# A change to a kernel

A Trainium2 kernel in raw Bass. Each change is traced through the code before it is run; then its result is given, and at the end why.

## The inputs

From the reference program:

~~~python
kernel_name = 'mk_adj_preln_d1_adj_r2_3eb7bd'
_drawn_inputs = setup_inputs
def setup_inputs(seed: int=0):
    np.random.seed(seed)
    _w = jnp.asarray
    def _rec_inputs():
        import jax
        import jax.numpy as jnp
        _gk = jax.random.key(seed)
        x = -0.0002928 + 1 * jax.random.normal(jax.random.fold_in(_gk, 1), (4096, 256), jnp.float32)
        _w = (1.0 + jnp.arange(4096, dtype=jnp.float32)) ** (-0.5)
        _w = _w / _w.mean()
        _pij = jnp.clip(0.000976562 * _w[:, None] * _w[None, :], 0.0, 1.0)
        _a = jax.random.uniform(jax.random.fold_in(_gk, 2), (4096, 4096)) < _pij
        adj = _a.astype(jnp.int32)
        return (x, adj)
    x, adj = _rec_inputs()
    def _L0_gnn_setup():
        import jax, jax.numpy as jnp
        import numpy as np
        N, D_IN, D_OUT = (4096, 256, 256)
        key = jax.random.key(seed)
        ks = jax.random.split(key, 8)
        scale_in = 1.0 / np.sqrt(D_IN)
        scale_cat = 1.0 / np.sqrt(2 * D_OUT)
        return {'x': jax.random.normal(ks[0], (N, D_IN), dtype=jnp.float32), 'adj': jax.random.randint(ks[1], (N, N), 0, 2, dtype=jnp.int32), 'W_self': jax.random.uniform(ks[2], (D_IN, D_OUT), jnp.float32, -scale_in, scale_in), 'b_self': jax.random.uniform(ks[3], (D_OUT,), jnp.float32, -scale_in, scale_in), 'W_nb': jax.random.uniform(ks[4], (D_IN, D_OUT), jnp.float32, -scale_in, scale_in), 'b_nb': jax.random.uniform(ks[5], (D_OUT,), jnp.float32, -scale_in, scale_in), 'W_comb': jax.random.uniform(ks[6], (2 * D_OUT, D_OUT), jnp.float32, -scale_cat, scale_cat), 'b_comb': jax.random.uniform(ks[7], (D_OUT,), jnp.float32, -scale_cat, scale_cat)}
    _L0_gnn_all = _L0_gnn_setup()
    _L0_gnn_in = {k: v for k, v in _L0_gnn_all.items() if k in ('W_self', 'b_self', 'W_nb', 'b_nb', 'W_comb', 'b_comb')}
    del _L0_gnn_all
    return {'x': x, 'adj': adj, 'L0_gnn_W_self': _L0_gnn_in['W_self'], 'L0_gnn_b_self': _L0_gnn_in['b_self'], 'L0_gnn_W_nb': _L0_gnn_in['W_nb'], 'L0_gnn_b_nb': _L0_gnn_in['b_nb'], 'L0_gnn_W_comb': _L0_gnn_in['W_comb'], 'L0_gnn_b_comb': _L0_gnn_in['b_comb']}
def setup_inputs(seed=0):
    import zlib
    import numpy as np
    out = dict(_drawn_inputs(seed))
    spreads = {}
    factors = {'L0_gnn_b_self': 5.977, 'L0_gnn_b_nb': 5.284, 'L0_gnn_b_comb': 3.14}
    for name, (base, spread) in spreads.items():
        noise = np.random.default_rng([zlib.crc32(name.encode()), seed]).standard_normal(out[name].shape)
        drawn = base * np.exp(spread * noise) if base else spread * noise
        out[name] = jnp.asarray(drawn.astype(out[name].dtype))
    for name, factor in factors.items():
        out[name] = (out[name] * factor).astype(out[name].dtype)
    return out
~~~

## The kernel

This version passes the check below. Parts that the changes do not touch are left out, as marked.

~~~python
from contextlib import ExitStack
import concourse.bass as bass
from concourse import mybir
ALU = mybir.AluOpType
ACT = mybir.ActivationFunctionType
F32 = mybir.dt.float32
F16 = mybir.dt.float16
I32 = mybir.dt.int32
P = 128
EPS = 1e-5
LIMIT = 256.0
MAGNITUDE = 0x7FFFFFFF
EXPONENT = 0x7F800000
# ... lines 14 to 20 stand in the diff
HALF = COLS // 2
WIDTHS = (HALF, COLS, COLS, COLS, HALF)
# ... lines 23 to 26 left out
LAST = (3, 11, 19, 27, 31)
UNITS = 32
# ... lines 29 to 35 stand in the diff
RING = 3
# ... lines 37 to 40 left out
QUARTERS = ((1, 1), (0, 0), (1, 0), (0, 1))
def block_of(u):
    return max(b for b in range(BLOCKS) if FIRST[b] <= u)
def gnn_kernel(nc, x_nat, x_turned, x_t, adj_t, w_near, w_own, out):
    D = 256
    KC = D // P
    rows_dram = nc.dram_tensor("rows_dram", (3, 32, P), F32, kind="Internal").ap()
    rd_dram = nc.dram_tensor("rd_dram", (BLOCKS, 2 * COLS), F32, kind="Internal").ap()
    with ExitStack() as ctx:
        def sb(name, shape, dt):
            return ctx.enter_context(nc.sbuf_tensor(name, shape, dt))
        def psum(name):
            return ctx.enter_context(nc.psum_tensor(name, [P, COLS], F32))
        def sem(name):
            return ctx.enter_context(nc.semaphore(name))
        xs = sb("xs", [P, GROUPS, 1024], F32)
# ... lines 57 to 59 left out
        parts = sb("parts", [P, 2, 8, 2, P], F32)
        h_t = sb("h_t", [P, 2, KC, COLS], F32)
        counts = sb("counts", [P, 2, COLS], F16)
# ... lines 63 to 86 stand in the diff
        steep_bias = sb("steep_bias", [P, 1], F32)
# ... lines 88 to 92 left out
        bias = sb("bias", [P, KC], F32)
        unscale_col = sb("unscale_col", [P, 1], F32)
        deg = sb("deg", [P, 8], F32)
# ... lines 96 to 104 stand in the diff
        b_comb_cols = own_w[:, 1028:1030]
        abs_wn = stage[:, 2304:2816].rearrange("p (c n) -> p c n", c=KC)
        share_left = stage[:, 2816:2944]
        share = stage[:, 2944:3072]
        unscale = stage[:, 3072:3200]
        rescale = stage[:, 3200:3328]
# ... lines 111 to 113 left out
        x_rows = [xs[:, g, :] for g in range(LATE)] + [raw_half(1 + (g - LATE) // 2, (g - LATE) % 2)
                                                       for g in range(LATE, GROUPS)]
# ... lines 116 to 121 stand in the diff
        x_wide = late[:, 0:2048].rearrange("p (h e n) -> p h e n", h=2, e=2)
        comb_wide = late[:, 2048:4096].rearrange("p (q n) -> p q n", q=4)
# ... lines 124 to 141 left out
        ps_wn, ps_ws, ps_colsum, ps_cols = bank[0], bank[1], bank[2], bank[3]
        def turn_bank(n):
            return bank[4 + n % 4]
        def z_bank(g, side):
            return turn_bank(6 * g + 2 + side) if g < LATE else bank[4 + side]
        def s_bank(g, half):
            if g in (0, 2):
                return bank[g + half]
            return turn_bank(6 * g + 6 + half) if g < LATE else bank[6 + half]
# ... lines 151 to 158 left out
        x_landed = [sem(f"x_landed{g}") for g in range(GROUPS)]
        turned_landed = [sem(f"turned_landed{g}") for g in range(GROUPS)]
        late_cleared = sem("late_cleared")
        columns_ready = sem("columns_ready")
        rows_ready = sem("rows_ready")
# ... lines 164 to 179 stand in the diff
        xt_last_landed = sem("xt_last_landed")
# ... lines 181 to 206 left out
        wn_ready = sem("wn_ready")
# ... lines 208 to 222 stand in the diff
        ht_ready = sem("ht_ready")
# ... lines 224 to 229 stand in the diff
        t_ready = sem("t_ready")
# ... lines 231 to 262 left out
        def _(sp):
            def load_x(g):
                sp.dma_start(x_rows[g], x_nat[g]).then_inc(x_landed[g], 16)
            def load_turned(g):
                sp.dma_start(xs[:, g, :], x_turned[g - LATE]).then_inc(turned_landed[g], 16)
            def load_raw(step):
# ... lines 269 to 278 stand in the diff
            load_x(6)
            load_x(7)
            load_turned(4)
            sp.wait_ge(moments_ready, 5)
            load_raw(1)
            load_turned(5)
            sp.wait_ge(moments_ready, 7)
            load_raw(2)
            load_turned(6)
            sp.wait_ge(moments_ready, 8)
# ... lines 289 to 292 left out
            for b in (BLOCKS - 2, BLOCKS - 1):
                for k, (side, half) in enumerate(QUARTERS):
                    sp.wait_ge(out_ready, 4 * b + k + 1)
                    sp.dma_start(out[:, half, side, x_cols(b)], x_out(b)[:, half, side, :]).then_inc(stored_last, 16)
# ... lines 297 to 372 stand in the diff
                i, slot = mean_place(g)
                pool.dma_start(mean_wide[:, (g - LATE) % 2, :],
                               rows_dram[i, 4 * slot:4 * slot + 4].rearrange("(o q) n -> o (q n)", o=1)
                               .broadcast_to([P, COLS])).then_inc(mean_landed[g], 16)
            def spread_rstd(i, first_g, n):
                slot = rstd_slot(first_g)
                batch, row = rstd_place(first_g)
# ... lines 380 to 385 stand in the diff
            nc.gpsimd.memset(half_neg[:], -0.5).then_inc(half_neg_ready, 1)
# ... lines 387 to 390 left out
            nc.gpsimd.memset(first[:], 0.0).then_inc(first_zero, 1)
# ... lines 392 to 420 stand in the diff
                c = n // P
# ... lines 422 to 429 left out
                if b < BLOCKS - 2:
                    for k, (side, half) in enumerate(QUARTERS):
                        pool.wait_ge(out_ready, 4 * b + k + 1)
                        pool.dma_start(out[:, half, side, x_cols(b)], x_out(b)[:, half, side, :]).then_inc(stored, 16)
# ... lines 434 to 436 left out
        def _(act):
            def normalise(g):
# ... lines 439 to 451 stand in the diff
                        nc.scalar.copy(parts[:, g % 2, o:o + 2, :, :],
                                       z_bank(g, side)[:, :].rearrange("p (s h n) -> p h s n", s=2, h=2)
                                       ).then_inc(z_ready, 1)
                    else:
                        for s in range(2):
                            q = 2 * side + s
                            last = nc.scalar.activation(parts[:, g % 2, o:o + 2, s, :],
                                                        z_bank(g, side)[:, s * D:(s + 1) * D]
                                                        .rearrange("p (h n) -> p h n", h=2), ACT.Identity,
                                                        bias=zero_col[:, 0:1], scale=rstd[:, g, q:q + 1])
                        last.then_inc(z_ready, 1)
# ... lines 463 to 465 left out
            def store_rows(i, n):
                act.wait_ge(rows_ready, i + 1)
                for k in range(4):
                    act.dma_start(rows_dram[i, 0:n, 32 * k:32 * (k + 1)],
                                  rows[32 * k:32 * k + n, i, :]).then_inc(rows_stored[i], 16)
# ... lines 471 to 473 left out
            def take_s(g, half):
                act.wait_ge(s_in_psum, 2 * g + half + 1)
                nc.scalar.copy(xs[:, g, half * COLS:(half + 1) * COLS], s_bank(g, half)[:, :]).then_inc(s_ready, 1)
            def convert(step):
# ... lines 478 to 484 left out
                nc.scalar.activation(mask[:, u % RING, A11:A22 + 1, s * COLS:(s + 1) * COLS],
                                     raw[:, step % RAWS, :].rearrange("p (q n) -> p q n", q=4), ACT.Sigmoid,
                                     bias=steep_bias[:], scale=2 * STEEP).then_inc(converted, 1)
# ... lines 488 to 495 left out
            nc.scalar.activation(abs_wn.rearrange("p c n -> p (c n)"), ps_wn[:, :], ACT.Abs).then_inc(abs_ready, 1)
            nc.scalar.copy(wn_first.rearrange("p c n -> p (c n)"), ps_wn[:, :]).then_inc(wn_first_ready, 1)
            normalise(0)
# ... lines 499 to 507 stand in the diff
            take_high(0)
            take_s(1, 0)
            take_s(1, 1)
# ... lines 511 to 513 left out
            for g in range(2, GROUPS):
# ... lines 515 to 518 left out
                if g < LATE:
                    take_s(g, 0)
# ... lines 521 to 527 stand in the diff
            convert(9)
# ... lines 529 to 544 left out
            for c in range(4):
                last = nc.scalar.activation(spread[:, c * P:(c + 1) * P], ident[:], ACT.Relu, bias=zero_col[:, 0:1],
                                            scale=rdeg[:, c:c + 1])
            last.then_inc(diag_ready, 1)
# ... lines 549 to 553 left out
        def _(dve):
            def take_moments(g):
                dve.wait_ge(x_landed[g], 16)
# ... lines 557 to 588 stand in the diff
                mean = columns[:, i, 0:end_g - first_g, :]
# ... lines 590 to 608 stand in the diff
                h = h_of(g)
                nc.vector.tensor_tensor(h, h, mean_wide[:, (g - LATE) % 2, :].rearrange("p (c n) -> p c n", c=1)
                                        .broadcast_to([P, KC, COLS]), ALU.add).then_inc(mean_added, 1)
            def take_s(g):
                dve.wait_ge(rstd_landed[(g - LATE) // 2], 16)
                dve.wait_ge(s_in_psum, 2 * g + 2)
# ... lines 615 to 620 stand in the diff
                    nc.vector.tensor_copy(h_t[:, g % 2, c, :], turn_bank(6 * g - 2 + c)[:, :]).then_inc(ht_ready, 1)
            def take_ht_first(side):
                dve.wait_ge(ht_in_psum, side + 1)
                nc.vector.tensor_copy(h_t[:, 0, :, side * D:(side + 1) * D].rearrange("p c (q n) -> p c q n", q=2),
                                      turn_bank(side)[:, :].rearrange("p (q c n) -> p c q n", q=2, c=KC)
                                      ).then_inc(ht_ready, 1)
# ... lines 627 to 636 stand in the diff
                nc.vector.tensor_tensor(f[:, T1], f[:, B12], f[:, B11], ALU.subtract).then_inc(t1_ready, 1)
                nc.vector.tensor_tensor(f[:, T3], f[:, B22], f[:, B12], ALU.subtract)
                dve.wait_ge(t1_ready, g + 1)
                nc.vector.tensor_tensor(f[:, T2], f[:, B22], f[:, T1], ALU.subtract).then_inc(t2_ready, 1)
                dve.wait_ge(t2_ready, g + 1)
                nc.vector.tensor_tensor(f[:, T4], f[:, B21], f[:, T2], ALU.subtract).then_inc(t_ready, 1)
            def take_low(g):
                dve.wait_ge(high_ready, g + 1)
                t = slice(2 * g, 2 * g + 2)
                nc.vector.tensor_tensor(ops[:, :, t, 1, :], parts[:, g % 2, 0:7, :, :], ops[:, :, t, 0, :],
                                        ALU.subtract).then_inc(low_ready, 1)
            def a_side(u):
# ... lines 649 to 658 left out
                target = counts if first_of_block else counts_pair
# ... lines 660 to 728 left out
            def finish(b, k):
                side, half = QUARTERS[k]
                target = x_out(b)[:, half, side, :]
# ... lines 732 to 736 left out
                nc.vector.scalar_tensor_tensor(out=target, in0=quarter(b, side, half), scalar=0.0, in1=target,
                                               op0=ALU.max, op1=ALU.add).then_inc(out_ready, 1)
# ... lines 739 to 745 stand in the diff
                                    ALU.mult, ALU.max).then_inc(left_ready, 1)
            dve.wait_ge(left_ready, 1)
            nc.vector.scalar_tensor_tensor(out=share, in0=ps_colsum[:, P:D], scalar=1.0 / LIMIT, in1=share_left,
                                           op0=ALU.mult, op1=ALU.max).then_inc(share_ready, 1)
# ... lines 750 to 752 left out
            dve.wait_ge(unscale_ready, 1)
# ... lines 754 to 777 stand in the diff
            b_side(1)
            take_moments(6)
            take_moments(7)
            means(1, LATER, GROUPS)
            take_low(0)
            take_mean(3)
# ... lines 784 to 798 stand in the diff
                for b in range(BLOCKS - 1):
# ... lines 800 to 821 left out
            nc.vector.tensor_tensor(comb(b, 4), comb(b, 5), comb(b, 2), ALU.add).then_inc(c22_ready, 1)
            for k in range(4):
                add_self(b, k)
# ... lines 825 to 830 stand in the diff
                                            start=(m == 0), stop=(m == KC - 1))
                return last
            def transpose_first(side):
                for s in range(2):
                    k = 2 * s + side
                    pe.wait_ge(h_ready, 2 * side + s + 1)
                    for c in range(KC):
                        last = nc.tensor.transpose(turn_bank(side)[:, (2 * s + c) * P:(2 * s + c + 1) * P],
                                                   xs[:, 0, k * D + c * P:k * D + (c + 1) * P], ident[:])
                last.then_inc(ht_in_psum, 1)
            def transpose_h(g):
                pe.wait_ge(h_ready, 4 * g + 4)
                for c in range(KC):
# ... lines 844 to 851 stand in the diff
                            q = 2 * side + s
                            last = nc.tensor.transpose(turn_bank(n)[:, q * P:(q + 1) * P],
                                                       xs[:, g, k * D + c * P:k * D + (c + 1) * P], ident[:])
                    last.then_inc(ht_in_psum, 1)
            def make_z(g):
                w = wn_first if g == 0 else wn
                for side in range(2):
                    if g < LATE:
                        pe.wait_ge(ht_ready, side + 1 if g == 0 else 2 * g + 2)
# ... lines 861 to 867 stand in the diff
                        q = 2 * side + s
                        for c in range(KC):
                            last = nc.tensor.matmul(z_bank(g, side)[:, s * D:(s + 1) * D],
                                                    h_of(g)[:, c, q * P:(q + 1) * P], w[:, c, :],
                                                    start=(c == 0), stop=(c == KC - 1))
                    last.then_inc(z_in_psum, 1)
            def make_s(g, half):
                if g == 1:
                    pe.wait_ge(z_ready, 2 * g + half + 1)
                elif g == 2:
                    pe.wait_ge(cols_ready, 2)
# ... lines 879 to 885 stand in the diff
                last.then_inc(s_in_psum, 1)
            def bias_column(half):
                for c in range(2 * KC):
                    wc = wc_own if c < KC else wc_near
                    nc.tensor.matmul(ps_cols[:, half:half + 1], wc[:, c % KC, half * P:(half + 1) * P],
                                     b_cols[:, c:c + 1], start=(c == 0), stop=(c == 2 * KC - 1))
# ... lines 892 to 898 stand in the diff
                for p, slot, o in PRODUCTS:
                    if e == 0 and p in (P6, P7, P5, P3):
                        pe.wait_ge({P6: s2_ready, P7: s3_ready, P5: s1_ready, P3: s4_ready}[p], u + 1)
                    for s in range(2):
                        for part in range(2):
                            left = e * COLS + s * HALF
                            last = nc.tensor.matmul(product_out(0, p), ops[:, o, 2 * g + s, part, :],
# ... lines 906 to 938 left out
            def degrees(b):
# ... lines 940 to 944 left out
                for side in range(2):
                    for c in range(n):
                        sources = [(kind, s) for kind in ((0,) if side else (0, 1)) for s in range(COLS // WIDTHS[b])]
                        for i, (kind, s) in enumerate(sources):
                            left = s * WIDTHS[b]
                            if b == BLOCKS - 1:
                                rows = slice(left + c * P, left + (c + 1) * P)
                            else:
                                rows = slice(left + c, left + WIDTHS[b], n)
                            last = nc.tensor.matmul(misc[:, n * side + c:n * side + c + 1],
                                                    counts[:, kind, rows], ones_column[:],
                                                    start=(i == 0), stop=(i == len(sources) - 1))
                last.then_inc(deg_summed, 1)
# ... lines 958 to 966 stand in the diff
            pe.wait_ge(abs_ready, 1)
            for c in range(KC):
                last = nc.tensor.matmul(ps_colsum[:, 0:D], ones[:], abs_wn[:, c, :], start=(c == 0), stop=(c == KC - 1))
            last.then_inc(colsum_ready, 1)
# ... lines 971 to 981 stand in the diff
            pe.wait_ge(first_ready, 1)
# ... lines 983 to 992 left out
                    sum_group(g - LAG)
# ... lines 994 to 1000 stand in the diff
            def begin(u, p, taken, taken_first):
# ... lines 1002 to 1059 left out
def kernel(x, adj, L0_gnn_W_self, L0_gnn_b_self, L0_gnn_W_nb, L0_gnn_b_nb, L0_gnn_W_comb, L0_gnn_b_comb):
# ... lines 1061 to 1064 left out
    N, D = x.shape
    KC = D // P
# ... lines 1067 to 1078 left out
    columns = [np.asarray(b).reshape(KC, P).T for b in (L0_gnn_b_self, L0_gnn_b_nb)]
    def rows(w):
        return np.asarray(w).reshape(KC, P, D).transpose(1, 0, 2).reshape(P, KC * D)
    w_comb = np.asarray(L0_gnn_W_comb)
    arrays = {
        "x_nat": x_nat,
# ... lines 1085 to 1091 stand in the diff
    arrays = {name: np.ascontiguousarray(a) for name, a in arrays.items()}
# ... lines 1093 to 1099 left out
~~~

## The check

Each version is built for the chip and then run in the instruction-level simulator with its race detector on. The run must end, and the outputs must be finite and agree with the reference within bounds. A version can fail by a data race, a semaphore race, a deadlock, NaN or inf, wrong values, a read of memory that it has not written, or a refusal by the build. The simulator fills memory that was never written with NaN and refuses most reads of bytes that still belong to an earlier tile.

## Change 1, to the kernel above

~~~diff
--- before.py
+++ after.py
@@ -14,7 +14,7 @@
 INVERSE = 254 << 23
 TINY = 1e-30
 STEEP = 32.0
-WARM_UP = 10
+WARM_UP = 6
 PAIRS = 16
 GROUPS = 8
 COLS = 512
@@ -29,7 +29,7 @@
 LAG = 3
 LATE = 3
 LATER = 5
-LATE_CHAINS = ((3, 5), (5, 8))
+CHAINS = ((0, 2), (2, 3), (3, 5), (5, 8))
 CONVERSIONS = ((), (0,), (1,), (2, 3), (4,), (5,), (6, 7), ())
 SUMS = {2: 0, 4: 1, 6: 2, 7: 3}
 RAWS = 4
@@ -63,24 +63,13 @@
         counts_pair = sb("counts_pair", [P, 2, COLS], F16)
         w_all = sb("w_all", [P, 2, KC, D], F32)
         moments = sb("moments", [P, GROUPS, 4, 6], F32)
-        mean_sum = sb("mean_sum", [P, 4], F32)
-        mean_gap = sb("mean_gap", [P, 4], F32)
-        mean_neg = sb("mean_neg", [P, 4], F32)
-        half_gap = sb("half_gap", [P, 4], F32)
-        square_sum = sb("square_sum", [P, 4], F32)
-        within = sb("within", [P, 4], F32)
-        between = sb("between", [P, 4], F32)
-        var_eps = sb("var_eps", [P, 4], F32)
         half_neg = sb("half_neg", [P, 4], F32)
-        guess = sb("guess", [P, 2, 4], F32)
-        newton_a = sb("newton_a", [P, 4], F32)
-        newton_b = sb("newton_b", [P, 4], F32)
         rstd = sb("rstd", [P, GROUPS, 4], F32)
-        shift = sb("shift", [P, GROUPS, 4], F32)
-        late_a = sb("late_a", [P, GROUPS - LATE, 4], F32)
-        late_b = sb("late_b", [P, GROUPS - LATE, 4], F32)
-        late_var = sb("late_var", [P, GROUPS - LATE, 4], F32)
-        late_guess = sb("late_guess", [P, GROUPS - LATE, 4], F32)
+        shift = sb("shift", [P, LATE, 4], F32)
+        newton_a = sb("newton_a", [P, GROUPS, 4], F32)
+        newton_b = sb("newton_b", [P, GROUPS, 4], F32)
+        var_eps = sb("var_eps", [P, GROUPS, 4], F32)
+        guess = sb("guess", [P, GROUPS, 4], F32)
         columns = sb("columns", [P, 3, 8, 4], F32)
         rows = sb("rows", [P, 3, 32], F32)
         mean_wide = sb("mean_wide", [P, 2, COLS], F32)
@@ -96,9 +85,10 @@
         rdeg = sb("rdeg", [P, 8], F32)
         wn, ws = w_all[:, 0], w_all[:, 1]
         stage = mask[:, RING - 1, :, :].rearrange("p s n -> p (s n)").bitcast(F32)
-        near, own_w = stage[:, 0:1024], stage[:, 1024:2054]
-        wn_t = near[:, 0:512].rearrange("p (c n) -> p c n", c=KC)
-        wc_near = near[:, 512:1024].rearrange("p (c n) -> p c n", c=KC)
+        near = stage[:, 0:1024].rearrange("p (c k n) -> p c k n", c=KC, k=2)
+        own_w = stage[:, 1024:2054]
+        wn_t = near[:, :, 0, :]
+        wc_near = near[:, :, 1, :]
         ws_t = own_w[:, 0:512].rearrange("p (c n) -> p c n", c=KC)
         wc_own = own_w[:, 512:1024].rearrange("p (c n) -> p c n", c=KC)
         b_cols = own_w[:, 1024:1028]
@@ -116,6 +106,8 @@
         def mean_place(g):
             return (0, g - LATE) if g < LATER else (1, g - LATER)
         def rstd_place(g):
+            if g == 0:
+                return (0, LATER - LATE)
             return (1, 3 + g - LATE) if g < LATER else (2, g - LATER)
         rstd_wide = h_t[:, :, :, :].rearrange("p r c n -> p (r c) n")
         late = parts[:, :, :, :, :].rearrange("p r o s n -> p (r o s n)")
@@ -164,16 +156,10 @@
         rows_stored = [sem(f"rows_stored{i}") for i in range(3)]
         mean_landed = [sem(f"mean_landed{g}") for g in range(GROUPS)]
         mean_added = sem("mean_added")
-        late_sums_ready = sem("late_sums_ready")
-        late_between_ready = sem("late_between_ready")
-        late_var_ready = sem("late_var_ready")
-        late_guess_ready = sem("late_guess_ready")
-        late_newton_ready = sem("late_newton_ready")
-        late_rstd_ready = sem("late_rstd_ready")
-        rstd_landed = [sem(f"rstd_landed{i}") for i in range(3)]
+        rstd_landed = [sem(f"rstd_landed{i}") for i in range(4)]
         late_h_ready = sem("late_h_ready")
         late_summed = sem("late_summed")
-        near_landed = sem("near_landed")
+        near_landed = [sem(f"near_landed{c}") for c in range(KC)]
         own_landed = sem("own_landed")
         raw_landed = [sem(f"raw_landed{i}") for i in range(RAWS)]
         xt_landed = sem("xt_landed")
@@ -208,15 +194,13 @@
         cols_summed = sem("cols_summed")
         cols_ready = sem("cols_ready")
         moments_ready = sem("moments_ready")
-        sums_ready = sem("sums_ready")
-        spread_ready = sem("spread_ready")
+        chain_summed = sem("chain_summed")
         between_ready = sem("between_ready")
         var_ready = sem("var_ready")
         guess_ready = sem("guess_ready")
-        newton_a_ready = sem("newton_a_ready")
-        newton_b_ready = sem("newton_b_ready")
         newton_ready = sem("newton_ready")
         rstd_ready = sem("rstd_ready")
+        mean_summed = sem("mean_summed")
         shift_ready = sem("shift_ready")
         h_ready = sem("h_ready")
         ht_in_psum = sem("ht_in_psum")
@@ -224,6 +208,7 @@
         z_in_psum = sem("z_in_psum")
         z_ready = sem("z_ready")
         s_in_psum = sem("s_in_psum")
+        s_first_ready = sem("s_first_ready")
         s_ready = sem("s_ready")
         t1_ready = sem("t1_ready")
         t2_ready = sem("t2_ready")
@@ -269,10 +254,10 @@
                 if step >= RAWS:
                     sp.wait_ge(converted, step - RAWS + 1)
                 sp.dma_start(raw[:, step % RAWS, :], adj_t[step]).then_inc(raw_landed[step % RAWS], 16)
-            load_x(0)
-            sp.dma_start(near, w_near).then_inc(near_landed, 16)
+            for c in range(KC):
+                sp.dma_start(near[:, c].rearrange("p k n -> p (k n)"), w_near[c]).then_inc(near_landed[c], 16)
             sp.dma_start(own_w, w_own).then_inc(own_landed, 16)
-            for g in range(1, 6):
+            for g in range(6):
                 load_x(g)
             load_turned(3)
             load_raw(0)
@@ -297,76 +282,51 @@
             sp.wait_ge(stored_last, 128)
         @block.gpsimd
         def _(pool):
-            def normaliser(g):
+            def mean_of(g):
                 pool.wait_ge(moments_ready, g + 1)
-                if g == 1:
-                    pool.wait_ge(shift_ready, 1)
                 m = moments[:, g]
-                nc.gpsimd.tensor_tensor(mean_sum[:], m[:, :, 1], m[:, :, 4], ALU.add)
-                nc.gpsimd.tensor_tensor(mean_gap[:], m[:, :, 1], m[:, :, 4], ALU.subtract)
-                nc.gpsimd.tensor_tensor(square_sum[:], m[:, :, 2], m[:, :, 5], ALU.add).then_inc(sums_ready, 1)
-                pool.wait_ge(sums_ready, g + 1)
-                nc.gpsimd.tensor_scalar(within[:], square_sum[:], 1.0 / D, EPS, ALU.mult, ALU.add)
-                nc.gpsimd.tensor_scalar(mean_neg[:], mean_sum[:], -0.5, None, ALU.mult)
-                nc.gpsimd.tensor_scalar(half_gap[:], mean_gap[:], 0.5, None, ALU.mult).then_inc(spread_ready, 1)
-                pool.wait_ge(spread_ready, g)
-                nc.gpsimd.tensor_tensor(between[:], half_gap[:], half_gap[:], ALU.mult).then_inc(between_ready, 1)
-                pool.wait_ge(between_ready, g + 1)
-                nc.gpsimd.tensor_tensor(var_eps[:], between[:], within[:], ALU.add).then_inc(var_ready, 1)
-                pool.wait_ge(var_ready, g + 1)
-                nc.gpsimd.tensor_tensor(guess[:, 0, :], var_eps[:], half_neg[:], ALU.pow).then_inc(guess_ready, 1)
-                pool.wait_ge(guess_ready, g + 1)
-                for i in range(2):
-                    target = guess[:, 1, :] if i == 0 else rstd[:, g, :]
-                    nc.gpsimd.tensor_tensor(newton_a[:], var_eps[:], guess[:, i, :],
-                                            ALU.mult).then_inc(newton_a_ready, 1)
-                    pool.wait_ge(newton_a_ready, 2 * g + i + 1)
-                    nc.gpsimd.tensor_tensor(newton_b[:], newton_a[:], guess[:, i, :],
-                                            ALU.mult).then_inc(newton_b_ready, 1)
-                    pool.wait_ge(newton_b_ready, 2 * g + i + 1)
-                    nc.gpsimd.tensor_scalar(newton_a[:], newton_b[:], -0.5, 1.5,
-                                            ALU.mult, ALU.add).then_inc(newton_ready, 1)
-                    pool.wait_ge(newton_ready, 2 * g + i - 1)
-                    nc.gpsimd.tensor_tensor(target, newton_a[:], guess[:, i, :], ALU.mult).then_inc(rstd_ready, 1)
-                    pool.wait_ge(rstd_ready, 2 * g + i + 1)
-                nc.gpsimd.tensor_tensor(shift[:, g, :], mean_neg[:], rstd[:, g, :], ALU.mult).then_inc(shift_ready, 1)
-            def late_normaliser(j):
-                first_g, end_g = LATE_CHAINS[j]
+                nc.gpsimd.tensor_tensor(shift[:, g, :], m[:, :, 1], m[:, :, 4], ALU.add).then_inc(mean_summed, 1)
+            def mean_negated(g):
+                pool.wait_ge(mean_summed, g + 1)
+                return nc.gpsimd.tensor_scalar(shift[:, g, :], shift[:, g, :], -0.5, None, ALU.mult)
+            def chain_guess(j):
+                first_g, end_g = CHAINS[j]
                 n = end_g - first_g
                 pool.wait_ge(moments_ready, end_g)
-                late = slice(first_g - LATE, end_g - LATE)
-                m = moments[:, first_g:end_g]
-                nc.gpsimd.tensor_tensor(late_a[:, late], m[:, :, :, 1], m[:, :, :, 4], ALU.subtract)
-                nc.gpsimd.tensor_tensor(late_b[:, late], m[:, :, :, 2], m[:, :, :, 5], ALU.add).then_inc(late_sums_ready, 1)
-                pool.wait_ge(late_sums_ready, 2 * j + 1)
-                nc.gpsimd.tensor_scalar(late_var[:, late], late_b[:, late], 1.0 / D, EPS, ALU.mult, ALU.add)
-                nc.gpsimd.tensor_scalar(late_guess[:, late], late_a[:, late], 0.5, None,
-                                        ALU.mult).then_inc(late_sums_ready, 1)
-                pool.wait_ge(late_sums_ready, 2 * j + 2)
-                nc.gpsimd.tensor_tensor(late_a[:, late], late_guess[:, late], late_guess[:, late],
-                                        ALU.mult).then_inc(late_between_ready, 1)
-                pool.wait_ge(late_between_ready, j + 1)
-                nc.gpsimd.tensor_tensor(late_var[:, late], late_a[:, late], late_var[:, late],
-                                        ALU.add).then_inc(late_var_ready, 1)
-                pool.wait_ge(late_var_ready, j + 1)
-                nc.gpsimd.tensor_tensor(late_guess[:, late], late_var[:, late],
+                g = slice(first_g, end_g)
+                m = moments[:, g]
+                nc.gpsimd.tensor_tensor(newton_a[:, g], m[:, :, :, 1], m[:, :, :, 4], ALU.subtract)
+                nc.gpsimd.tensor_tensor(newton_b[:, g], m[:, :, :, 2], m[:, :, :, 5], ALU.add).then_inc(chain_summed, 1)
+                pool.wait_ge(chain_summed, 2 * j + 1)
+                nc.gpsimd.tensor_scalar(guess[:, g], newton_a[:, g], 0.5, None, ALU.mult)
+                nc.gpsimd.tensor_scalar(var_eps[:, g], newton_b[:, g], 1.0 / D, EPS,
+                                        ALU.mult, ALU.add).then_inc(chain_summed, 1)
+                pool.wait_ge(chain_summed, 2 * j + 2)
+                nc.gpsimd.tensor_tensor(newton_a[:, g], guess[:, g], guess[:, g], ALU.mult).then_inc(between_ready, 1)
+                pool.wait_ge(between_ready, j + 1)
+                nc.gpsimd.tensor_tensor(var_eps[:, g], newton_a[:, g], var_eps[:, g], ALU.add).then_inc(var_ready, 1)
+                pool.wait_ge(var_ready, j + 1)
+                nc.gpsimd.tensor_tensor(guess[:, g], var_eps[:, g],
                                         half_neg[:, :].rearrange("p (g q) -> p g q", g=1).broadcast_to([P, n, 4]),
-                                        ALU.pow).then_inc(late_guess_ready, 1)
-                pool.wait_ge(late_guess_ready, j + 1)
+                                        ALU.pow).then_inc(guess_ready, 1)
+            def chain_newton(j):
+                first_g, end_g = CHAINS[j]
+                g = slice(first_g, end_g)
+                pool.wait_ge(guess_ready, j + 1)
                 for i in range(2):
-                    target = late_guess[:, late] if i == 0 else rstd[:, first_g:end_g]
-                    nc.gpsimd.tensor_tensor(late_a[:, late], late_var[:, late], late_guess[:, late],
-                                            ALU.mult).then_inc(late_newton_ready, 1)
-                    pool.wait_ge(late_newton_ready, 6 * j + 3 * i + 1)
-                    nc.gpsimd.tensor_tensor(late_b[:, late], late_a[:, late], late_guess[:, late],
-                                            ALU.mult).then_inc(late_newton_ready, 1)
-                    pool.wait_ge(late_newton_ready, 6 * j + 3 * i + 2)
-                    nc.gpsimd.tensor_scalar(late_a[:, late], late_b[:, late], -0.5, 1.5,
-                                            ALU.mult, ALU.add).then_inc(late_newton_ready, 1)
-                    pool.wait_ge(late_newton_ready, 6 * j + 3 * i + 3)
-                    nc.gpsimd.tensor_tensor(target, late_a[:, late], late_guess[:, late],
-                                            ALU.mult).then_inc(late_rstd_ready, 1)
-                    pool.wait_ge(late_rstd_ready, 2 * j + i + 1)
+                    target = guess[:, g] if i == 0 else rstd[:, g]
+                    nc.gpsimd.tensor_tensor(newton_a[:, g], var_eps[:, g], guess[:, g], ALU.mult).then_inc(newton_ready, 1)
+                    pool.wait_ge(newton_ready, 6 * j + 3 * i + 1)
+                    nc.gpsimd.tensor_tensor(newton_b[:, g], newton_a[:, g], guess[:, g],
+                                            ALU.mult).then_inc(newton_ready, 1)
+                    pool.wait_ge(newton_ready, 6 * j + 3 * i + 2)
+                    nc.gpsimd.tensor_scalar(newton_a[:, g], newton_b[:, g], -0.5, 1.5,
+                                            ALU.mult, ALU.add).then_inc(newton_ready, 1)
+                    pool.wait_ge(newton_ready, 6 * j + 3 * i + 3)
+                    nc.gpsimd.tensor_tensor(target, newton_a[:, g], guess[:, g], ALU.mult).then_inc(rstd_ready, 1)
+                    pool.wait_ge(rstd_ready, 2 * j + i + 1)
+            def shift_by(g):
+                nc.gpsimd.tensor_tensor(shift[:, g, :], shift[:, g, :], rstd[:, g, :], ALU.mult).then_inc(shift_ready, 1)
             def spread_mean(g):
                 if g >= LATER:
                     pool.wait_ge(mean_added, g - LATER + 1)
@@ -380,6 +340,11 @@
                 pool.dma_start(rstd_wide[:, slot:slot + n, :],
                                rows_dram[batch, 4 * row:4 * (row + n)].rearrange("(o g q) n -> o g (q n)", o=1, q=4)
                                .broadcast_to([P, n, COLS])).then_inc(rstd_landed[i], 16)
+            def spread_first():
+                batch, row = rstd_place(0)
+                pool.dma_start(xs[:, 0, COLS:2 * COLS],
+                               rows_dram[batch, 4 * row:4 * row + 4].rearrange("(o q) n -> o (q n)", o=1)
+                               .broadcast_to([P, COLS])).then_inc(rstd_landed[3], 16)
             nc.gpsimd.memset(columns[:], 0.0).then_inc(late_cleared, 1)
             nc.gpsimd.memset(steep_bias[:], -STEEP).then_inc(steep_ready, 1)
             nc.gpsimd.memset(zero_col[:], 0.0).then_inc(zero_ready, 1)
@@ -392,29 +357,41 @@
             pool.wait_ge(first_zero, 1)
             nc.gpsimd.memset(first[0:1, :], 1.0).then_inc(first_ready, 1)
             pool.wait_ge(half_neg_ready, 1)
-            pool.wait_ge(var_ready, 1)
-            nc.gpsimd.tensor_tensor(guess[:, 0, :], var_eps[:], half_neg[:], ALU.pow).then_inc(guess_ready, 1)
-            for g in range(1, LATE):
-                normaliser(g)
-            late_normaliser(0)
+            mean_of(0)
+            mean_negated(0).then_inc(shift_ready, 1)
+            chain_guess(0)
+            mean_of(1)
+            mean_negated(1)
+            chain_newton(0)
+            shift_by(1)
+            chain_guess(1)
+            mean_of(2)
+            mean_negated(2)
+            chain_newton(1)
+            shift_by(2)
+            chain_guess(2)
             pool.wait_ge(rows_stored[0], 64)
             spread_mean(3)
             spread_mean(4)
+            pool.wait_ge(ht_in_psum, 2)
+            spread_first()
+            chain_newton(2)
+            chain_guess(3)
             pool.wait_ge(rows_stored[1], 64)
-            spread_mean(5)
             pool.wait_ge(s_in_psum, 4)
             spread_rstd(0, 3, 2)
-            late_normaliser(1)
+            spread_mean(5)
             spread_mean(6)
+            chain_newton(3)
             pool.wait_ge(rows_stored[2], 64)
             pool.wait_ge(s_in_psum, 6)
             spread_rstd(1, 5, 2)
             spread_mean(7)
-            pool.wait_ge(s_ready, 8)
+            pool.wait_ge(s_ready, 6)
             spread_rstd(2, 7, 1)
             pool.wait_ge(low_ready, GROUPS)
             pool.dma_start(x_out(0), x_t[:, :, :, x_cols(0)]).then_inc(xt_landed, 16)
-            pool.wait_ge(s_ready, 2 * GROUPS)
+            pool.wait_ge(s_ready, 2 * GROUPS - 2)
             pool.dma_start(x_last, x_t[:, :, :, x_cols(BLOCKS - 1)]).then_inc(xt_last_landed, 16)
             for b in range(BLOCKS - 1):
                 n = WIDTHS[b]
@@ -439,13 +416,16 @@
                 act.wait_ge(shift_ready, g + 1)
                 for k in (0, 2, 1, 3):
                     nc.scalar.activation(xs[:, g, k * D:(k + 1) * D], xs[:, g, k * D:(k + 1) * D], ACT.Relu,
-                                         bias=shift[:, g, k:k + 1], scale=rstd[:, g, k:k + 1]).then_inc(h_ready, 1)
+                                         bias=shift[:, g, k:k + 1],
+                                         scale=rstd[:, g, k:k + 1] if g > 0 else 1.0).then_inc(h_ready, 1)
             def take_z(g):
                 if g >= LATE:
-                    act.wait_ge(late_rstd_ready, 2 if g < LATER else 4)
+                    act.wait_ge(rstd_ready, 6 if g < LATER else 8)
                 for side in range(2):
                     o = B21 if side else B11
                     act.wait_ge(z_in_psum, 2 * g + side + 1)
+                    if g == 1 and side == 0:
+                        act.wait_ge(z_ready, 2)
                     if g >= 2 and side == 0:
                         act.wait_ge(low_ready, g - 1)
                     if g < LATE:
@@ -499,9 +479,7 @@
             act.wait_ge(ws_folded, 1)
             nc.scalar.copy(ws.rearrange("p c n -> p (c n)"), ps_ws[:, :]).then_inc(ws_ready, 1)
             normalise(1)
-            take_s(0, 0)
-            take_s(0, 1)
-            store_rows(0, 8)
+            store_rows(0, 12)
             normalise(2)
             act.wait_ge(zero_ready, 1)
             take_z(1)
@@ -521,7 +499,7 @@
                     take_s(g, 1)
                 if g + 2 < GROUPS:
                     make_h(g + 2)
-                if g == LATER - 1:
+                if g == LATE:
                     store_rows(2, 12)
             take_high(GROUPS - 1)
             convert(8)
@@ -557,32 +535,6 @@
                 for k in range(4):
                     last = nc.vector.bn_stats(moments[:, g, k, :], x_rows[g][:, k * D:(k + 1) * D])
                 last.then_inc(moments_ready, 1)
-            def normaliser(g):
-                dve.wait_ge(moments_ready, g + 1)
-                m = moments[:, g]
-                nc.vector.tensor_tensor(mean_sum[:], m[:, :, 1], m[:, :, 4], ALU.add)
-                nc.vector.tensor_tensor(mean_gap[:], m[:, :, 1], m[:, :, 4], ALU.subtract)
-                nc.vector.tensor_tensor(square_sum[:], m[:, :, 2], m[:, :, 5], ALU.add).then_inc(sums_ready, 1)
-                dve.wait_ge(sums_ready, g + 1)
-                nc.vector.tensor_scalar(within[:], square_sum[:], 1.0 / D, EPS, ALU.mult, ALU.add)
-                nc.vector.scalar_tensor_tensor(out=between[:], in0=mean_gap[:], scalar=0.25, in1=mean_gap[:],
-                                               op0=ALU.mult, op1=ALU.mult).then_inc(between_ready, 1)
-                dve.wait_ge(between_ready, g + 1)
-                nc.vector.tensor_tensor(var_eps[:], within[:], between[:], ALU.add).then_inc(var_ready, 1)
-                dve.wait_ge(guess_ready, g + 1)
-                for i in range(2):
-                    target = guess[:, 1, :] if i == 0 else rstd[:, g, :]
-                    nc.vector.tensor_tensor(newton_a[:], var_eps[:], guess[:, i, :],
-                                            ALU.mult).then_inc(newton_a_ready, 1)
-                    dve.wait_ge(newton_a_ready, 2 * g + i + 1)
-                    nc.vector.scalar_tensor_tensor(out=newton_b[:], in0=newton_a[:], scalar=-0.5, in1=guess[:, i, :],
-                                                   op0=ALU.mult, op1=ALU.mult).then_inc(newton_b_ready, 1)
-                    dve.wait_ge(newton_b_ready, 2 * g + i + 1)
-                    nc.vector.scalar_tensor_tensor(out=target, in0=newton_b[:], scalar=1.5, in1=guess[:, i, :],
-                                                   op0=ALU.add, op1=ALU.mult).then_inc(rstd_ready, 1)
-                    dve.wait_ge(rstd_ready, 2 * g + i + 1)
-                nc.vector.scalar_tensor_tensor(out=shift[:, g, :], in0=mean_sum[:], scalar=-0.5, in1=rstd[:, g, :],
-                                               op0=ALU.mult, op1=ALU.mult).then_inc(shift_ready, 1)
             def means(i, first_g, end_g):
                 dve.wait_ge(moments_ready, end_g)
                 g = slice(first_g, end_g)
@@ -590,19 +542,22 @@
                 if i == 0:
                     dve.wait_ge(late_cleared, 1)
                 nc.vector.tensor_tensor(mean, moments[:, g, :, 1], moments[:, g, :, 4], ALU.add).then_inc(late_summed, 1)
-                if i == 1:
-                    dve.wait_ge(late_rstd_ready, 2)
+                dve.wait_ge(rstd_ready, 2 if i == 0 else 6)
+                if i == 0:
+                    nc.vector.tensor_copy(columns[:, 0, 2, :].rearrange("p (e s) -> p e s", e=2),
+                                          rstd[:, 0, :].rearrange("p (s e) -> p e s", e=2)).then_inc(columns_ready, 1)
+                else:
                     nc.vector.tensor_copy(columns[:, 1, 3:5, :], rstd[:, LATE:LATER, :]).then_inc(columns_ready, 1)
                 dve.wait_ge(late_summed, i + 1)
                 nc.vector.tensor_scalar(mean, mean, -0.5, None, ALU.mult).then_inc(columns_ready, 1)
-                turn(i, 2 * i + 1)
+                turn(i, 2 * i + 2)
             def turn(i, ready):
                 dve.wait_ge(columns_ready, ready)
                 nc.vector.transpose(rows[:, i, :], columns[:, i, :, :].rearrange("p g q -> p (g q)")).then_inc(rows_ready, 1)
             def turn_rstd():
-                dve.wait_ge(late_rstd_ready, 4)
+                dve.wait_ge(rstd_ready, 8)
                 nc.vector.tensor_copy(columns[:, 2, 0:3, :], rstd[:, LATER:GROUPS, :]).then_inc(columns_ready, 1)
-                turn(2, 4)
+                turn(2, 5)
             def take_mean(g):
                 dve.wait_ge(turned_landed[g], 16)
                 dve.wait_ge(mean_landed[g], 16)
@@ -615,6 +570,12 @@
                 for half in range(2):
                     nc.vector.tensor_tensor(xs[:, g, half * COLS:(half + 1) * COLS], s_bank(g, half)[:, :],
                                             rstd_wide[:, rstd_slot(g), :], ALU.mult).then_inc(s_ready, 1)
+            def take_s_first():
+                dve.wait_ge(rstd_landed[3], 16)
+                dve.wait_ge(s_in_psum, 2)
+                for half in range(2):
+                    nc.vector.tensor_tensor(xs[:, 0, half * COLS:(half + 1) * COLS], s_bank(0, half)[:, :],
+                                            xs[:, 0, COLS:2 * COLS], ALU.mult).then_inc(s_first_ready, 1)
             def take_ht(g):
                 for c in range(KC):
                     dve.wait_ge(ht_in_psum, 2 * g + c + 1)
@@ -627,10 +588,16 @@
             def take_z_first(side):
                 o = B21 if side else B11
                 dve.wait_ge(z_in_psum, side + 1)
-                nc.vector.tensor_tensor(parts[:, 0, o:o + 2, :, :],
-                                        turn_bank(2 + side)[:, :].rearrange("p (s h n) -> p h s n", s=2, h=2),
-                                        rescale.rearrange("p (h s n) -> p h s n", h=1, s=1).broadcast_to([P, 2, 2, P]),
-                                        ALU.mult).then_inc(z_ready, 1)
+                dve.wait_ge(rstd_ready, 2)
+                for s in range(2):
+                    q = 2 * s + side
+                    last = nc.vector.scalar_tensor_tensor(
+                        out=parts[:, 0, o:o + 2, s, :],
+                        in0=turn_bank(2 + side)[:, s * D:(s + 1) * D].rearrange("p (h n) -> p h n", h=2),
+                        scalar=rstd[:, 0, q:q + 1],
+                        in1=rescale.rearrange("p (h n) -> p h n", h=1).broadcast_to([P, 2, P]),
+                        op0=ALU.mult, op1=ALU.mult)
+                last.then_inc(z_ready, 1)
             def b_side(g):
                 f = parts[:, g % 2]
                 dve.wait_ge(z_ready, 2 * g + 2)
@@ -739,7 +706,6 @@
             nc.vector.memset(ones[:], 1.0).then_inc(ones_ready, 1)
             nc.vector.memset(ones_column[:], 1.0).then_inc(column_ready, 1)
             take_moments(0)
-            normaliser(0)
             take_moments(1)
             dve.wait_ge(colsum_ready, 1)
             nc.vector.tensor_scalar(share_left, ps_colsum[:, 0:P], 1.0 / LIMIT, TINY,
@@ -754,24 +720,24 @@
             nc.vector.tensor_scalar(rescale.bitcast(I32), unscale.bitcast(I32), -1.0, float(INVERSE),
                                     ALU.mult, ALU.add).then_inc(rescale_ready, 1)
             take_ht_first(0)
+            take_moments(2)
             take_ht_first(1)
-            take_moments(2)
             dve.wait_ge(rescale_ready, 1)
-            take_z_first(0)
             for half in range(2):
                 for c in range(KC):
                     part = slice(half * P, (half + 1) * P)
                     last = nc.vector.tensor_tensor(wn[:, c, part],
                                                    ps_wn[:, c * D + half * P:c * D + (half + 1) * P], rescale, ALU.mult)
             last.then_inc(wn_ready, 1)
-            take_z_first(1)
             take_moments(3)
             take_moments(4)
             means(0, LATE, LATER)
+            take_z_first(0)
+            take_ht(1)
+            take_z_first(1)
             dve.wait_ge(cols_summed, 1)
             nc.vector.tensor_tensor(bias[:], ps_cols[:, 0:2], b_comb_cols, ALU.add).then_inc(cols_ready, 1)
             nc.vector.tensor_copy(unscale_col[:, :], ps_cols[:, 2:3]).then_inc(cols_ready, 1)
-            take_ht(1)
             b_side(0)
             take_moments(5)
             take_ht(2)
@@ -784,15 +750,17 @@
             take_mean(4)
             for g in range(2, GROUPS):
                 b_side(g)
+                take_low(g - 1)
+                if g == 2:
+                    take_s_first()
+                if g >= LATE:
+                    take_s(g)
+                if g == LATE:
+                    turn_rstd()
                 if LATER <= g + 2 < GROUPS:
                     take_mean(g + 2)
-                take_low(g - 1)
                 if g in SUMS:
                     a_side(SUMS[g])
-                if g == LATE:
-                    turn_rstd()
-                if g >= LATE:
-                    take_s(g)
             take_low(GROUPS - 1)
             for u in range(FIRST[1], UNITS):
                 a_side(u)
@@ -825,6 +793,12 @@
                 finish(b, k)
         @block.tensor
         def _(pe):
+            def fold_near(m):
+                pe.wait_ge(near_landed[m], 16)
+                for c in range(KC):
+                    last = nc.tensor.matmul(ps_wn[:, c * D:(c + 1) * D], wn_t[:, m, c * P:(c + 1) * P], wc_near[:, m, :],
+                                            start=(m == 0 and c == 0), stop=(m == KC - 1 and c == KC - 1))
+                return last
             def fold(w_t, wc, target, c):
                 for m in range(KC):
                     last = nc.tensor.matmul(target[:, c * D:(c + 1) * D], w_t[:, m, c * P:(c + 1) * P], wc[:, m, :],
@@ -844,8 +818,6 @@
                     n = 6 * g - 2 + c
                     if g == 2:
                         pe.wait_ge(z_ready, c + 1)
-                    elif g > 2:
-                        pe.wait_ge(s_ready, 2 * (g - 2) + c + 1)
                     for side in range(2):
                         for s in range(2):
                             k = 2 * s + side
@@ -861,7 +833,7 @@
                     else:
                         pe.wait_ge(late_h_ready, g - LATE + 1)
                     if g == LATE:
-                        pe.wait_ge(s_ready, 2 + side + 1)
+                        pe.wait_ge(s_ready, side + 1)
                     elif g > LATE:
                         pe.wait_ge(z_ready, 2 * (g - 1) + side + 1)
                     for s in range(2):
@@ -879,7 +851,7 @@
                 elif g == LATE:
                     pe.wait_ge(z_ready, 2 * (g - 1) + half + 1)
                 elif g > LATE:
-                    pe.wait_ge(s_ready, 2 * (g - 1) + half + 1)
+                    pe.wait_ge(s_ready, 2 * (g - 2) + half + 1)
                 for c in range(KC):
                     last = nc.tensor.matmul(s_bank(g, half)[:, :], ws[:, c, half * P:(half + 1) * P],
                                             h_of(g)[:, c, :], start=(c == 0), stop=(c == KC - 1))
@@ -892,7 +864,8 @@
             def sum_group(g):
                 u, e = g // 2, g % 2
                 if g == 0:
-                    pe.wait_ge(s_ready, 6)
+                    pe.wait_ge(s_first_ready, 2)
+                    pe.wait_ge(s_ready, 4)
                 if e == 0:
                     pe.wait_ge(converted, 2 * u + 2)
                 pe.wait_ge(low_ready, g + 1)
@@ -958,9 +931,8 @@
             pe.wait_ge(ones_ready, 1)
             for _ in range(WARM_UP):
                 nc.tensor.matmul(ps_colsum[:, 0:P], ones[:], ones[:], start=True, stop=True)
-            pe.wait_ge(near_landed, 16)
-            for c in range(KC):
-                last = fold(wn_t, wc_near, ps_wn, c)
+            for m in range(KC):
+                last = fold_near(m)
             last.then_inc(wn_folded, 1)
             pe.wait_ge(own_landed, 16)
             bias_column(0)
@@ -971,11 +943,12 @@
             pe.wait_ge(ident_ready, 1)
             for c in range(KC):
                 last = fold(ws_t, wc_own, ps_ws, c)
-                transpose_first(c)
             last.then_inc(ws_folded, 1)
+            transpose_first(0)
+            bias_column(1)
+            transpose_first(1)
             pe.wait_ge(wn_first_ready, 1)
             make_z(0)
-            bias_column(1)
             pe.wait_ge(ws_ready, 1)
             pe.wait_ge(wn_ready, 1)
             make_s(0, 0)
@@ -994,7 +967,7 @@
             for g in range(GROUPS - LAG, GROUPS - 1):
                 sum_group(g)
             pe.wait_ge(column_ready, 1)
-            pe.wait_ge(s_ready, 2 * GROUPS)
+            pe.wait_ge(s_ready, 2 * GROUPS - 2)
             degrees(0)
             sum_group(GROUPS - 1)
             pe.wait_ge(z_ready, 2 * GROUPS)
@@ -1085,7 +1058,7 @@
         "x_turned": x_turned,
         "x_t": x_t,
         "adj_t": np.concatenate(steps, axis=0),
-        "w_near": np.concatenate([rows(np.asarray(L0_gnn_W_nb).T), rows(w_comb[D:])], axis=1),
+        "w_near": np.concatenate([np.asarray(L0_gnn_W_nb).T.reshape(KC, P, D), w_comb[D:].reshape(KC, P, D)], axis=2),
         "w_own": np.concatenate([rows(np.asarray(L0_gnn_W_self).T), rows(w_comb[:D]), *columns,
                                  np.asarray(L0_gnn_b_comb).reshape(KC, P).T], axis=1),
     }
~~~

### Trace

1. The hunks in order.
- Constants: `WARM_UP` 6; `CHAINS` covers groups 0 to 7 in four chains.
- SBUF: small scratch is replaced by per-group `newton_a`, `newton_b`, `var_eps`, `guess`; `shift` holds 3 groups.
- `near` becomes (c k n), loaded by two DMAs on two semaphores.
- `rstd_place(0)` is (0, 2); `rstd_landed` has 4 entries; `chain_summed`, `mean_summed`, `s_first_ready` are new.
- SP: near and own weights load before x.
- Pool: `mean_of`, `mean_negated`, `chain_guess`, `chain_newton`, `shift_by`, `spread_first`, and a new order.
- ACT: group 0 uses scale 1.0; `take_s(0)` goes; `store_rows(0, 12)`; `store_rows(2)` moves to g == 3; `take_z(1)` waits `z_ready` 2.
- DVE: normaliser removed, `means` copies rstd 0, `take_s_first` added, `take_z_first` scales by rstd, loop reordered.
- PE: `fold_near`, moved transposes and `bias_column(1)`, shifted `s_ready` counts.
- Host: `w_near` becomes (KC, P, 512).

2. Do the algebra and layout of group 0 agree? ACT makes relu(x - mean), since `shift[:, 0]` is -0.5 times the summed half means and the scale is 1.0. A positive rstd factors out of relu, so Z and S each need it once. `take_ht_first` puts row quarter k = 2s+side at column block 2·side+s. `take_z_first` uses `q = 2 * s + side` as the rstd index for block s of that side: correct. For S, the copy sends rstd index 2s+e to column slot 2e+s, again the h_t order. Slot 2 of batch 0 becomes rows 8 to 11, within `store_rows(0, 12)`, and `spread_first` reads `4 * 2` to 12. The values match.

3. Shapes of the weight path: `w_near[c]` is [128, 512]; `near[:, c]` holds the transposed W_nb chunk, then the W_comb chunk. `wn_t[:, m, ...]` and `wc_near[:, m, :]` hold what `rows` gave before. `fold_near` starts only at m=0, c=0. Is the c=1 half then added to stale data? The PSUM page of the Trainium skill says a first_mm matmul clears the written bits of the whole 2 KiB bank over its quadrants. M is 128, so (0,1) finds clear bits and overwrites; m=1 accumulates in both halves. `near_landed[m]` guards each chunk, and the increment on the last matmul follows all four.

4. Pool counts. `mean_summed` reaches 1, 2, 3 against `g + 1`. `chain_summed` is waited at 2j+1 and 2j+2 with two increments per chain. `newton_ready` has six per chain: chain 0 ends at 6, chain 1 at 12, chain 3 at 24. `rstd_ready` ends at 2, 4, 6, 8. `take_z` waits 6 for groups 3 and 4 and 8 for 5 to 7: chains 2 and 3. `shift_ready` is 1 from `mean_negated(0)`, then 2 and 3.
Is `mean_negated(1)`, which has no increment, ordered with `shift_by(1)`? `chain_newton(0)` issues increments after it and waits for them. Pool's queue is strict FIFO per core and both operations use the same partitions, so a completed later instruction covers it. In-place writes to `guess`, `newton_a` and `var_eps` each follow a wait on their last reader.

5. DVE counts in `columns_ready`: `means(0)` gives 2 and turns at 2; `means(1)` gives 4 and turns at 4; `turn_rstd` gives 5 and turns at 5. `rstd_ready` 2 protects the copy of rstd 0; 6 protects groups 3 and 4. `late_cleared` stands before the first column write.

6. `spread_first` writes `xs[:, 0, 512:1024]`, the old h of quarters 2 and 3. Who still reads it? `transpose_first(0)` reads quarters 0 and 2, `transpose_first(1)` reads 1 and 3; `pool.wait_ge(ht_in_psum, 2)` follows both. Moments and ACT writes precede the transposes through `h_ready`. `take_s_first` waits `rstd_landed[3]` 16 and `s_in_psum` 2. Half 0 reads the upper block; half 1 then overwrites it in place. Here tensor_tensor has no two-port mode to split the in-place access. One PSUM input and one SBUF input are legal.

7. Banks: S(0) stays in banks 0 and 1 longer. The next writer is `sum_group(0)`, which now waits `s_first_ready` 2 and `s_ready` 4 (groups 1 and 2). S(2) goes to banks 2 and 3. `make_s(0, 0)` follows `wn_ready` and `ws_ready`, so the readers of banks 0 and 1 are done. `wn` is now written before `make_z(0)` is known finished, but the old code also wrote it before side 1 of `make_z(0)`, after waiting only for side 0, and that reads `wn_first`. ACT's copy from bank 0 precedes the h increments that lead to DVE's read.

8. `s_ready` now counts ACT 1 to 4, then DVE 5 to 14. `make_z(3)` waits 1, 2 for banks 4, 5 held by S(1). `make_s(4)` waits 5, 6: S(3). `make_s(7)` waits 11, 12: S(6). `spread_rstd(2)` waits 6, after S(3); final waits are 14. Can DVE's fifth overtake ACT's fourth? `take_s(3)` follows `b_side(3)`, which needs `z_ready` 8 from `take_z(3)`; ACT took S(2) in the prior trip.

9. `z_ready`: DVE makes 1 and 2, ACT the rest. `take_z(1)` could previously overtake a later `take_z_first(1)`; `act.wait_ge(z_ready, 2)` closes that. Does it block? DVE reaches `take_z_first(1)` through `means(0)` (rstd_ready 2) and `take_ht(1)`, needing `normalise(1)`, which stands before `take_z(1)` on ACT. `transpose_h(1)` goes to banks 4 and 5 and its printed lines wait on no z. The removed wait for g > 2 was dead, as later groups take turned x.

10. Deadlock over the main loop. Trip 2: `take_s_first` needs Pool past `rows_stored[0]`; ACT stores right after `normalise(1)`, and `means(0)` needs only chain 0. `means(1)` needs chain 2, which Pool runs before waiting `rows_stored[1]`. `chain_guess(3)` needs moments 8, taken before `means(1)`; its predecessors need `shift_ready` 3, already given.
Trip 3: `take_s(3)` waits `rstd_landed[0]` and `s_in_psum` 8; neither needs `take_mean(5)`. `turn_rstd` waits `rstd_ready` 8; Pool's preceding `spread_mean(6)` needs `mean_added` 2, made before the loop. ACT's `make_h(5)` then `store_rows(2)` follow.
Trip 7: `take_low(6)` precedes `take_s(7)`. `sum_group(4)` uses `a_side(2)` from trip 6, so moving `take_s` ahead of `a_side` closes no cycle.
The place of `take_high(g - 1)` on ACT, in left-out lines 515 to 518, cannot be read; those lines stand before `make_h(g + 2)`, and no printed loop line holds it.

11. Late use of `rescale` in `stage` (mask slot 2): unit 2's conversion begins with `CONVERSIONS[4]`, after `take_z(1)` has waited for `z_ready` 2, and `a_side(2)`, which overwrites `rescale`, waits for that conversion. The new scratch is 560 bytes a partition against 640 removed.

12. No fault found. The riskiest access is the reuse of `xs[:, 0, 512:1024]` for the spread rstd, closed by `pool.wait_ge(ht_in_psum, 2)` and `dve.wait_ge(rstd_landed[3], 16)`. The residual risk is a cycle through unseen lines of the ACT and PE loops. The forecast is a pass.

Verdict before the run: it passes the check (chance of passing: 86 in 100).

### Result

The version passed the check.

## Why change 1 passed

A near version failed with a semaphore race:

~~~text
SemaphoreRace: Activation (I-460) increments semaphore 188:z_ready from 2 to 3 and is not ordered after DVE (I-842)'s wait for it >= 2, which can be met by DVE (I-837) (incremented it to 2) and also by this update: on hardware the wait may pass after either.
~~~

From that version to this one:

~~~diff
--- before.py
+++ after.py
@@ -425,4 +425,6 @@
                     o = B21 if side else B11
                     act.wait_ge(z_in_psum, 2 * g + side + 1)
+                    if g == 1 and side == 0:
+                        act.wait_ge(z_ready, 2)
                     if g >= 2 and side == 0:
                         act.wait_ge(low_ready, g - 1)
~~~

The place most easily broken is the count on `z_ready`. Change 1 puts `take_ht(1)` between `take_z_first(0)` and `take_z_first(1)` on DVE. `take_ht(1)` brings `ht_ready` to 4, which lets PE run `make_z(1)`; ACT's `take_z(1)` can then increment `z_ready` while DVE has made only one of its two increments.

`b_side(0)` waits `dve.wait_ge(z_ready, 2 * g + 2)`, that is 2, before reading `parts[:, 0]`, whose B21 part `take_z_first(1)` writes. The Trainium skill's VectorE page says the drain alone does not make a same-engine read after a write safe, though it measured that a semaphore or one intervening DVE op each removes the stale read, and here the `bias` and `unscale_col` ops stand between. The message faults the wait itself, whatever the data would have been.

The passing version adds `act.wait_ge(z_ready, 2)` under `if g == 1 and side == 0:`. ACT's first increment then always goes from 2 to 3. The near version differs only by lacking those lines, and the message reports that increment, by I-460, against DVE's wait I-842 for 2, likely the one in `b_side(0)`, with I-837 likely `take_z_first(1)`.

The rule behind the message: an increment that a wait did not count must be ordered after that wait or after the increments that the wait counted. Before change 1, `take_z_first(1)` was issued ahead of `take_ht(1)`, which supplied that order.

On a chip. No chip run of this version is shown, and a pass in the simulator leaves that open.

The trace in hindsight. The forecast was right. Step 9 decided it: it named the overtaking and closed it with `act.wait_ge(z_ready, 2)`, though it did not name the wait in `b_side(0)` that an early increment could meet. One phrase there is false of the kernel before change 1: "could previously overtake a later `take_z_first(1)`". There `take_z_first(1)` stood ahead of `take_ht(1)` on DVE, and `make_z(1)` needs `ht_ready` 4, so the change itself opened the overtaking. Step 10 left `take_high` and the unseen loop lines open; the pass shows no deadlock there in the simulator. Step 11's conversion timing also rested partly on the left-out ACT loop lines.

To carry over. When a reorder moves work that releases another engine ahead of an increment, check every semaphore both engines increment: the released engine's increment must be held until the earlier counts are in or until the wait for them has passed; otherwise that wait can be met by the wrong increment.
